# A change to a kernel

A Trainium2 kernel in raw Bass. Each change is traced through the code before it is run; then its result is given, and at the end why.

## The inputs

From the reference program:

~~~python
kernel_name = 'mk_cond_seq_d2_seqx_r4_c9cc2d'
~~~

The reference program's inputs, by name, type and shape:

~~~text
x: float32 [128, 64, 256]
itok_B_0_7: int32 [128]
itok_B_0_15: int32 [128]
L0_cond_Wi: float32 [8, 256, 1024]
L0_cond_bi: float32 [8, 1024]
L0_cond_Wo: float32 [8, 1024, 256]
L0_cond_bo: float32 [8, 256]
L0_cond_gamma: float32 [8, 256]
L0_cond_beta: float32 [8, 256]
L1_cond_down_W: float32 [64, 256]
L1_cond_down_b: float32 [64]
L1_cond_up_W: float32 [256, 64]
L1_cond_up_b: float32 [256]
L1_cond_expert_W: float32 [16, 64, 64]
L1_cond_expert_b: float32 [16, 64]
L1_cond_domain_emb: float32 [16, 64]
L1_cond_ln_gamma: float32 [256]
L1_cond_ln_beta: float32 [256]
~~~

## The kernel

This version passes the check below. Parts that the changes do not touch are left out, as marked.

~~~python
import concourse.bass as bass
from concourse import mybir
from contextlib import ExitStack
B, S, D = 128, 64, 256
E0, I = 8, 1024
E1, A = 16, 64
P = 128
KD, KI = D // P, I // P
TILES = B // 2 + E0 // 2
SLOTS = 2 * TILES
ENTRIES = E1 + 2
WCH, NCH = 512, 8
CHUNKS = E0 * NCH
QC = WCH // 2
FIRST_CHUNKS = NCH
SLOTS_W = 4
XS, HS, WS = 8.0, 8.0, 512.0
AS, CS = 8.0, 512.0
EPS0, EPS1 = 1e-12, 1e-5
# ... lines 20 to 30 stand in the diff
    ctx = ExitStack()
    with ctx:
        def sb(name, shape, dt=fp32):
            return ctx.enter_context(nc.sbuf_tensor(name, shape, dt))
        def pb(name, shape):
            return ctx.enter_context(nc.psum_tensor(name, shape, fp32))
        def sem(name):
            return ctx.enter_context(nc.semaphore(name))
        W = [sb(f"W{c}", [P, E0, 2, 2, QC], f16) for c in range(NCH)]
        w_flat = [w[:, :, :, :, :].rearrange("p e u r q -> p (e u r q)") for w in W]
        PLACE = 2 * WCH
        stage = sb("stage", [P, SLOTS_W, WCH])
        bo_t = sb("bo_t", [P, E0 * D])
        g_t = sb("g_t", [P, E0 * D])
        bi_c = sb("bi_c", [P, E0 * KI])
        gb_c = sb("gb_c", [P, E0 * 2 * KD])
        lng = sb("lng", [P, D])
        lnb = sb("lnb", [P, D])
        upT = sb("upT", [P, D])
        downT = sb("downT", [P, KD, 2, A])
        downb = sb("downb", [P, 1])
        ctab = sb("ctab", [P, ENTRIES, 2, D], f16)
# ... lines 53 to 56 left out
        x_nat = sb("x_nat", [P, 2, D])
        x_T = sb("x_T", [P, 2, KD, P])
        x_hi = sb("x_hi", [P, 2, KD, P], f16)
        x_lo = sb("x_lo", [P, 2, KD, P], f16)
        x_bo = sb("x_bo", [P, 2, D])
# ... lines 62 to 64 left out
        h_lo = sb("h_lo", [P, 2, KI, P], f16)
        st1 = sb("st1", [P, 9])
        mv1 = sb("mv1", [P, 2])
        rs1 = sb("rs1", [P, 1])
        z1 = sb("z1", [P, D])
        gb_tile = sb("gb_tile", [P, 2 * KD])
        yT = sb("yT", [P, KD, P])
        sel_tile = sb("sel_tile", [P, 2, P], f16)
        yg = sb("yg", [P, 2, D])
# ... lines 74 to 77 left out
        mv2 = sb("mv2", [P, 2])
        rs2 = sb("rs2", [P, 1])
        y = sb("y", [P, 2, D])
        neg_half = sb("neg_half", [P, 2])
        def home(c, place):
            return W[c][:, place, :, :, :].rearrange("p u r q -> p (u r q)").bitcast(fp32)
        first_stage = [home(m, E0 - 2) for m in range(FIRST_CHUNKS)]
        taken = [0] * NCH
        def early(c, *shape):
            n = shape[0] if len(shape) == 1 else shape[0] * shape[1]
            a = home(c, E0 - 1)[:, taken[c]:taken[c] + n]
            taken[c] += n
            return a if len(shape) == 1 else a.rearrange("p (a b) -> p a b", b=shape[1])
        ew = [early(0, E1 // 2, A), early(1, E1 // 2, A)]
        wt = [early(2, 8, A), yg[:, :, :].rearrange("p a (b c) -> p (a b) c", c=A)]
        embb = early(3, 4, GROUP)
        oh_all = early(3, 4, GROUP)
        sel9 = early(3, 4, GROUP)
        ones = early(3, P)
        rows9 = early(4, D)
        u_s = early(4, D)
        below = early(5, P)
        iota_r = early(5, SLOTS)
        at_slot = early(5, SLOTS)
        before = early(6, SLOTS)
        ahead = early(6, E0, E0)
        cube = early(6, E0, E0)
        iota_g = early(6, GROUP)
        rest = early(7, D)
# ... lines 107 to 114 stand in the diff
        cols = sb("cols", [P, 5])
        onehot = early(7, E0)
        two_pairs = early(7, E0)
        key = early(7, E0)
        count_i = early(7, E0).bitcast(i32)
        even_i = early(7, E0).bitcast(i32)
        place = early(7, E0)
        first = early(7, E0)
        where = early(7, E0)
        placed = early(7, E0)
        ord_f = early(7, E0)[0:1]
        slot = sb("slot", [P, 1])
        idx = sb("idx", [1, IDX_LEN], i32)
        p_h = [pb(f"p_h{n}", [P, KI, P]) for n in range(2)]
        p_o = pb("p_o", [P, 512])
        p_t = pb("p_t", [P, 512])
# ... lines 131 to 137 stand in the diff
        emb_in = sem("emb_in")
        rows_in = sem("rows_in")
        adapter_in = sem("adapter_in")
        bo_in = sem("bo_in")
        g_in = sem("g_in")
        ln_in = sem("ln_in")
        first_in = [sem(f"first_in{n}") for n in range(FIRST_CHUNKS)]
        w_in = [sem(f"w_in{n}") for n in range(SLOTS_W)]
        xnat_in = [sem(f"xnat_in{n}") for n in range(2)]
        xT_in = [sem(f"xT_in{n}") for n in range(2)]
        y_out = [sem(f"y_out{n}") for n in range(2)]
        CHUNK_READY, SRC_READY, TILE_READY, ALL_READY = 1, 2, 3, 4
# ... lines 150 to 152 left out
        sort_step = sem("sort_step")
# ... lines 154 to 162 left out
        idx_ready = sem("idx_ready")
        turned = sem("turned")
        wt_ready = sem("wt_ready")
        embb_ready = sem("embb_ready")
        u_summed = sem("u_summed")
        u_ready = sem("u_ready")
# ... lines 169 to 171 left out
        c_copied = sem("c_copied")
        c_hi = sem("c_hi")
        c_plain_hi = sem("c_plain_hi")
# ... lines 175 to 185 left out
        hhi_half = sem("hhi_half")
        hlo_half = sem("hlo_half")
# ... lines 188 to 190 left out
        mv1_done = sem("mv1_done")
        rs1_done = sem("rs1_done")
        z1_done = sem("z1_done")
        tr_done = sem("tr_done")
        gb_done = sem("gb_done")
        yT_done = sem("yT_done")
# ... lines 197 to 206 left out
        rs2_done = sem("rs2_done")
        z2_done = sem("z2_done")
# ... lines 209 to 211 left out
        def need(eng, s, value):
            if isinstance(value, int) and value <= 0:
                return
            eng.wait_ge(s, value)
        def index(eng, at, top):
            return nc.values_load(idx[0:1, bass.ds(at, 1)], engines=[eng.engine], min_val=0, max_val=top,
                                  skip_runtime_bounds_check_because="the sorting clips every index")
        def indices(eng, at, count, top):
            return nc.values_load_multi_w_load_instructions(
                idx[0:1, bass.ds(at, count)], engines=[eng.engine], min_val=0, max_val=top,
                skip_runtime_bounds_check_because="the sorting clips every index")[1]
        HALF = [slice(0, A), slice(A, 2 * A)]
        def own(parts_n):
            return a1_own[P - parts_n:P, :].rearrange("p (b s) -> p b s", s=S)[:, 0:4:3, :]
        def exists(i):
            return not isinstance(i, int) or 0 <= i < TILES
# ... lines 228 to 240 left out
        def loads(i, parity, each):
            n = 16 * each
            return ((i - parity) // 2 + 1) * n if isinstance(i, int) else (i - parity) * (n // 2) + n
        def w_loads(i, slot_n):
            if isinstance(i, int):
                return 16 * ((i - slot_n) // SLOTS_W + 1)
            return (i - slot_n) * (16 // SLOTS_W) + 16
        FIRST_ORDER = (0, 2, 1, 3, 4, 5, 6, 7)
# ... lines 249 to 267 stand in the diff
                    sp.dma_start(x_T[:, parity, :, S * n:S * n + S],
                                 t["xT"][bass.ds(b[n] * P, P), :].rearrange("p (k s) -> p k s", k=KD))\
                      .then_inc(xT_in[parity], 16)
            def load_natural(b, i, parity):
                need(sp, xbo_done, i - 1)
                for n in range(2):
                    sp.dma_start(x_nat[S * n:S * n + S, parity, :], t["x"][bass.ds(b[n] * S, S), :])\
                      .then_inc(xnat_in[parity], 16)
            def load_later(j, slot_n):
                if not isinstance(j, int) or j >= SLOTS_W:
                    sp.wait_ge(w_lo, j - (SLOTS_W - 1))
# ... lines 279 to 300 stand in the diff
            for j in range(AHEAD):
                load_later(j, j % SLOTS_W)
            sp.dma_start(g_t[:, :], t["gamma"].partition_broadcast(P)).then_inc(g_in, 16)
            for dst, name in ((lng, "ln_gamma"), (lnb, "ln_beta")):
                sp.dma_start(dst[:, :], t[name].partition_broadcast(P)).then_inc(ln_in, 16)
            sp.wait_ge(idx_ready, ALL_READY)
            def step(i, parity, weights):
# ... lines 308 to 312 left out
                if exists(i - 4):
                    sp.wait_ge(y_done, i - 3)
                    to = indices(sp, 2 * i + (IDX_DST - 8), 2, SLOTS - 1)
                    for n in range(2):
                        sp.dma_start(t["out"][bass.ds(to[n] * S, S), :], y[S * n:S * n + S, parity, :])\
                          .then_inc(y_out[parity], 16)
# ... lines 319 to 321 left out
            for n in range(2):
                sp.wait_ge(y_out[n], 16 * TILES)
        @block.gpsimd
        def _(pool):
# ... lines 326 to 336 left out
            pool.memset(neg_half[:, 0:1], -0.5).then_inc(const_ready, 1)
# ... lines 338 to 343 left out
            def link(ins):
                n_pool[0] += 1
                ins.then_inc(pool_step, 1)
                pool.wait_ge(pool_step, n_pool[0])
# ... lines 348 to 356 left out
            pool.wait_ge(emb_in, 2 * 16)
            def thrice(a):
                return a.unsqueeze(1).to_broadcast([a.shape[0], PARTS, a.shape[1]])
            link(pool.tensor_tensor(embb[HALF[0], 0:PARTS, 0:E1], thrice(exb[HALF[0], :]), thrice(emb[HALF[0], :]),
                                    ALU.add))
            link(pool.tensor_copy(embb[HALF[0], 0:PARTS, E1:E1 + 1], thrice(emb[HALF[0], 0:1])))
            pool.tensor_copy(embb[HALF[0], 0:PARTS, E1 + 1:E1 + 2], thrice(emb[HALF[0], E1 - 1:E1]))\
# ... lines 364 to 374 stand in the diff
                high = part_16[:, n * D:n * D + D]
                link(pool.tensor_copy(high, u_s[:, :] if n == 0 else rest[:, :]))
                at = slice(GROUP * n, GROUP * n + GROUP)
                link(pool.tensor_copy(parts[at, :], high[at, :]))
                if n == PARTS - 1:
                    pool.sem_inc(parts_ready, 1)
                else:
# ... lines 382 to 387 stand in the diff
                        pool.wait_ge(ln_in, 2 * 16)
                    pool.tensor_tensor(y[:, parity, :], y[:, parity, :], lng[:, :], ALU.mult).then_inc(zg_done, 1)
# ... lines 390 to 404 stand in the diff
                    need(pool, up_done, i - 3)
                    pool.tensor_copy(sel_tile[:, parity, :].rearrange("p (n s) -> p n s", n=2),
# ... lines 407 to 418 stand in the diff
            run(pool, step)
        @block.scalar
        def _(act):
# ... lines 422 to 427 stand in the diff
            for n in range(2):
                four = ph_flat[1][:, n * 4 * A:(n + 1) * 4 * A].rearrange("p (a b) -> p a b", b=A)
                nc.scalar.copy(wt[n].rearrange("p (a t) b -> p a t b", t=2),
                               four.unsqueeze(2).to_broadcast([P, 4, 2, A])).then_inc(wt_ready, 1)
            def copy_round(r, banks):
                for n in range(2):
                    act.wait_ge(c_round, 2 * r + n + 1)
# ... lines 435 to 451 stand in the diff
                act.wait_ge(s1_half, 2 * i + (half + 1))
                need(act, hlo_half, 2 * i + (half - 1))
                for c in range(half * KI // 2, (half + 1) * KI // 2):
                    ins = nc.scalar.activation(h[:, c, :], p_h[parity][:, c, :], ACT.Gelu,
                                               bias=bi_tile[:, parity, c:c + 1], scale=1.0 / (XS * WS))
                ins.then_inc(gelu_half, 1)
            def high_h(i, parity, half):
                cols_h = slice(half * KI // 2, (half + 1) * KI // 2)
                act.wait_ge(gelu_half, 2 * i + (half + 1))
                nc.scalar.activation(h_hi[:, parity, cols_h, :], h[:, cols_h, :], ACT.Copy, scale=HS)\
                    .then_inc(hhi_half, 1)
            def step(i, parity, weights):
                if weights:
                    act.wait_ge(w_in[weights[2]], w_loads(i, weights[2]))
                    high(weights[0], weights[1], stage[:, weights[2], :]).then_inc(w_hi, 1)
                if exists(i - 3):
# ... lines 468 to 473 stand in the diff
                        .then_inc(a1_hi, 1)
                if exists(i):
                    gelu(i, parity, 0)
                    high_h(i, parity, 0)
                    gelu(i, parity, 1)
                if isinstance(i, int) and i < 2:
                    copy_round(2 + i, [p_t[:, :], p_d[:, :]])
                if exists(i - 2):
                    act.wait_ge(tr_done, i - 1)
                    act.wait_ge(gb_done, i - 1)
                    for k in range(KD):
                        ins = nc.scalar.activation(yT[:, k, :], p_t[:, k * P:k * P + P], ACT.Identity,
                                                   bias=gb_tile[:, KD + k:KD + k + 1], scale=gb_tile[:, k:k + 1])
# ... lines 487 to 493 stand in the diff
            n_sort = [0]
            def link(ins):
                n_sort[0] += 1
                ins.then_inc(sort_step, 1)
                dve.wait_ge(sort_step, n_sort[0])
            v = nc.vector
            def wide(a):
                return a.unsqueeze(2).to_broadcast([a.shape[0], a.shape[1], E0])
# ... lines 502 to 517 stand in the diff
            link(v.tensor_tensor(tmp[:, 3:4], tmp[:, 2:3], tmp[:, 0:1], ALU.add))
            link(v.tensor_tensor(tmp[:, 2:3], tmp[:, 3:4], tmp[:, 1:2], ALU.add))
            link(v.tensor_scalar(cols[:, 2:3], tmp[:, 2:3], 2.0 * D, None, ALU.mult))
            dve.wait_ge(counted, 1)
            link(v.tensor_scalar(count_i[:, :], p_u[:, 0:E0], 1.0, None, ALU.add))
            link(v.tensor_scalar(even_i[:, :], count_i[:, :], 2 * B - 2, None, ALU.bitwise_and))
            link(v.tensor_copy(two_pairs[:, :], even_i[:, :]))
            link(v.scalar_tensor_tensor(key[:, :], two_pairs[:, :], float(E0), iota_e, ALU.mult, ALU.subtract))
            link(v.tensor_tensor(ahead[:, :, :], rows(key[:, :], E0), wide(key[:, :]), ALU.is_gt))
            link(v.tensor_reduce(place[:, :], ahead[:, :, :], AX.X, ALU.add))
# ... lines 528 to 534 stand in the diff
            dve.wait_ge(counted, 2)
            link(v.tensor_tensor(where[:, :], first[:, :], p_o[:, 0:E0], ALU.add))
            link(v.tensor_tensor(where[:, :], where[:, :], onehot[:, :], ALU.mult))
            link(v.tensor_reduce(slot[:, :], where[:, :], AX.X, ALU.add))
            v.tensor_scalar(at_slot[:, :], iota_r[:, :], slot[:, :], None, ALU.is_equal).then_inc(slots_ready, 1)
            v.tensor_scalar(before[:, :], iota_r[:, :], slot[:, :], None, ALU.is_gt).then_inc(cols_ready, 1)
            link(v.scalar_tensor_tensor(placed[:, :], place[:, :], float(PLACE), onehot[:, :], ALU.mult, ALU.mult))
            v.tensor_reduce(cols[:, 4:5], placed[:, :], AX.X, ALU.add).then_inc(cols_ready, 1)
            dve.wait_ge(src_row, 1)
            v.tensor_copy(idx[:, IDX_SRC:IDX_DST], p_t[0:1, 0:SLOTS]).then_inc(idx_ready, 1)
            iota_d = rows(iota_g[:, 0:ENTRIES], PARTS)
            v.tensor_scalar(oh_all[:, 0:PARTS, 0:ENTRIES], iota_d, tmp[:, 2:3], AS * CS, ALU.is_equal,
                            ALU.mult)\
                .then_inc(cols_ready, 1)
# ... lines 549 to 559 stand in the diff
                dve.wait_ge(xT_in[parity], loads(i, parity, 2))
                v.tensor_scalar(x_hi[:, parity, :, :], x_T[:, parity, :, :], XS, None, ALU.mult).then_inc(xhi_done, 1)
            def low_x(i, parity):
                dve.wait_ge(xhi_done, i + 1)
                v.scalar_tensor_tensor(x_lo[:, parity, :, :], x_T[:, parity, :, :], XS, x_hi[:, parity, :, :],
                                       ALU.mult, ALU.subtract).then_inc(x_split, 1)
            def low(out, place_n, staged):
                return v.scalar_tensor_tensor(W[out][:, bass.ds(place_n, 1), :, 1, :],
                                              staged.rearrange("p (a u q) -> p a u q", a=1, u=2),
                                              WS, W[out][:, bass.ds(place_n, 1), :, 0, :], ALU.mult, ALU.subtract)
            def low_round(r, banks):
                for n in range(2):
                    dve.wait_ge(c_hi, 2 * r + n + 1)
# ... lines 573 to 579 stand in the diff
                    low_x(0, 0)
# ... lines 581 to 600 stand in the diff
                v.scalar_tensor_tensor(h_lo[:, parity, cols_h, :], h[:, cols_h, :], HS, h_hi[:, parity, cols_h, :],
                                       ALU.mult, ALU.subtract).then_inc(hlo_half, 1)
            def step(i, parity, weights):
                if exists(i - 2):
                    dve.wait_ge(s2_done, i - 1)
                    dve.wait_ge(xbo_done, i - 1)
                    v.scalar_tensor_tensor(x_bo[:, parity, :], p_o[:, 0:D], 1.0 / (HS * WS), x_bo[:, parity, :],
                                           ALU.mult, ALU.add).then_inc(r1_done, 1)
                    dve.wait_ge(r1_done, i - 1)
# ... lines 610 to 617 stand in the diff
                    split_h(i - 1, 1 - parity, 1)
                if exists(i - 2):
                    dve.wait_ge(rs1_done, i - 1)
                    need(dve, tr_done, i - 2)
                    need(dve, yg_done, i - 2)
                    v.tensor_scalar(z1[:, :], x_bo[:, parity, :], mv1[:, 0:1], rs1[:, :], ALU.subtract, ALU.mult)\
                        .then_inc(z1_done, 1)
                if exists(i - 3):
# ... lines 626 to 638 stand in the diff
                    v.scalar_tensor_tensor(yg[:, 1 - parity, :], p_u[:, 0:D], 1.0 / (AS * CS), yg[:, 1 - parity, :],
                                           ALU.mult, ALU.add).then_inc(r2_done, 1)
# ... lines 641 to 660 stand in the diff
            mm(p_o[:, 0:E0], below[:, :], onehot[:, :], start=True, stop=True).then_inc(counted, 1)
            pe.wait_ge(expert_in, 2 * 16)
            pe.wait_ge(ident_ready, 1)
            for j in range(E1 // 2):
                two = ew[j // 4][HALF[0], 2 * (j % 4):2 * (j % 4) + 2, :].rearrange("p e o -> p (e o)")
                ins = nc.tensor.transpose(ph_flat[1][:, j * A:j * A + A], two, ident[HALF[0], 0:A])
            ins.then_inc(turned, 1)
            pe.wait_ge(slots_ready, 1)
            mm(p_t[0:1, 0:SLOTS], cols[:, 0:1], at_slot[:, :], start=True, stop=True).then_inc(src_row, 1)
            def c_tables(r, banks):
                for j in range(2 * r, 2 * r + 2):
                    for n in range(2):
                        both = wt[j // 4][HALF[n], 2 * (j % 4):2 * (j % 4) + 2, :].rearrange("p a b -> p (a b)")
# ... lines 674 to 682 stand in the diff
            ins.then_inc(tile_rows, 1)
            mm(p_o[:, 0:SLOTS], oh_all.rearrange("p a b -> p (a b)"), at_slot[:, :], start=True, stop=True)\
                .then_inc(sel_rows, 1)
# ... lines 686 to 698 stand in the diff
            def second_weights(place_reg, j):
                chunk, at = w_flat[NCH // 2 + j // 2], j % 2 * WCH
                return chunk[:, bass.ds(place_reg + at, D)], chunk[:, bass.ds(place_reg + (at + D), D)]
            def first_addresses(place_reg, cs):
                for k in range(KD):
# ... lines 704 to 710 left out
            def first_product(parity, place_reg, c):
                for k in range(KD):
# ... lines 713 to 715 left out
                    ins = mm(p_h[parity][:, c, :], lo, x_hi[:, parity, k, :], start=False, stop=(k == KD - 1))
                return ins
            def second_product(parity, place_reg, j):
                hi, lo = second_weights(place_reg, j)
                mm(p_o[:, 0:D], h_hi[:, parity, j, :], hi, start=(j == 0), stop=False)
                mm(p_o[:, 0:D], h_hi[:, parity, j, :], lo, start=False, stop=False)
                return mm(p_o[:, 0:D], h_lo[:, parity, j, :], hi, start=False, stop=(j == KI - 1))
# ... lines 723 to 728 stand in the diff
                def up():
                    need(pe, r2_done, i - 3)
                    pe.wait_ge(sel_done, i - 2)
                    mm(p_u[:, 0:D], sel_tile[:, 1 - parity, :], parts[:, :], start=True, stop=False)
                    pe.wait_ge(a1_lo, i - 2)
                    for n in range(2):
                        for part in range(2):
                            ins = mm(p_u[:, 0:D], a1s[:, n, :], up_weights(n, part), start=False,
                                     stop=(n == 1 and part == 1))
                    ins.then_inc(up_done, 1)
                def transpose():
                    pe.wait_ge(z1_done, i - 1)
                    for k in range(KD):
                        ins = nc.tensor.transpose(p_t[:, k * P:k * P + P], z1[:, k * P:k * P + P], ident[:, :])
# ... lines 743 to 754 stand in the diff
                            pe.wait_ge(w_first, c // 2 + 2)
                        if c in (1, 3, 5):
                            first_addresses(here, range(c + 1, c + 3))
                        ins = first_product(parity, here, c)
# ... lines 759 to 777 stand in the diff
                    pe.wait_ge(c_copied, 6)
                    c_tables(3, [p_t[:, :], p_d[:, :]])
                if isinstance(i, int) and i == 2:
                    pe.wait_ge(c_copied, 8)
                if isinstance(i, int) and i == 3:
                    pe.wait_ge(parts_ready, 1)
                    pe.wait_ge(c_plain, 1)
                    pe.wait_ge(idx_ready, ALL_READY)
                if exists(i - 1):
                    if isinstance(i, int) and i == 1:
                        pe.wait_ge(w_first, FIRST_CHUNKS)
                    elif weights:
                        pe.wait_ge(w_lo, i - 1)
                    else:
                        pe.wait_ge(w_lo, CHUNKS - FIRST_CHUNKS)
                    pe.wait_ge(hlo_half, 2 * i - 1)
                    need(pe, r1_done, i - 1)
                for j in range(KI):
                    if j == UP_AT and exists(i - 3):
                        up()
                    if j == TR_AT and exists(i - 2):
                        transpose()
                    if exists(i - 1):
                        if j == KI // 2:
                            pe.wait_ge(hlo_half, 2 * i)
                        ins = second_product(1 - parity, there, j)
# ... lines 804 to 810 stand in the diff
           L1_cond_expert_b, L1_cond_domain_emb, L1_cond_ln_gamma, L1_cond_ln_beta):
    import numpy as np
    import concourse.bacc as bacc
    from concourse.bass_utils import run_bass_kernel_spmd
    wi = np.asarray(L0_cond_Wi).reshape(E0, KD, P, I // WCH, WCH).transpose(0, 1, 3, 2, 4)
    wo = np.asarray(L0_cond_Wo).reshape(E0, NCH // 2, WCH // D, P, D).transpose(0, 1, 3, 2, 4)
    w = np.concatenate([wi.reshape(E0, NCH // 2, P, WCH), wo.reshape(E0, NCH // 2, P, WCH)], axis=1)
# ... lines 818 to 850 left out
~~~

## The check

Each version is built for the chip and then run in the instruction-level simulator with its race detector on. The run must end, and the outputs must be finite and agree with the reference within bounds. A version can fail by a data race, a semaphore race, a deadlock, NaN or inf, wrong values, a read of memory that it has not written, or a refusal by the build. The simulator fills memory that was never written with NaN and refuses most reads of bytes that still belong to an earlier tile. The race detector takes semaphore waits and drains, with what follows from them, as order. Queue order serves between TensorE's matmuls and transposes, except in the row-tile case below; on another engine it does not order a compute instruction's write after an earlier compute instruction's read, whatever the distance. It also counts as data races, when nothing orders them, two engines on one PSUM bank and 32-partition quadrant, reads included; two matmuls from different row tiles of one tiling mode into one bank and quadrant; and two Pool instructions in which different Q7 cores both read or both write the same 16 partitions, the cores being counted from each operand's start partition. A wait on an engine's compute instruction covers its earlier compute instructions. Most reads of SBUF or PSUM bytes last written under another tensor's name are refused, padding included.

## Change 1, to the kernel above

~~~diff
--- before.py
+++ after.py
@@ -20,11 +20,11 @@
 LEAD = NCH
 STEPS = TILES + 4
 GROUP, PARTS = 32, 3
-IDX_SRC, IDX_DST, IDX_DOM = 0, SLOTS, 2 * SLOTS
-IDX_POS = 3 * SLOTS
-IDX_EXP = IDX_POS + TILES
-IDX_CHUNK = IDX_EXP + TILES
-IDX_LEN = IDX_CHUNK + CHUNKS
+IDX_SRC, IDX_DST = 0, SLOTS
+IDX_EXP = 2 * SLOTS + 2
+IDX_CHUNK = IDX_EXP + TILES + 2
+IDX_PE = IDX_CHUNK + CHUNKS
+IDX_LEN = IDX_PE + 4 * STEPS
 def build(nc, t):
     fp32, f16, i32 = mybir.dt.float32, mybir.dt.float16, mybir.dt.int32
     ALU, ACT, AX = mybir.AluOpType, mybir.ActivationFunctionType, mybir.AxisListType
@@ -107,8 +107,7 @@
         exb = early(6, E1)
         emb = early(6, E1)
         part_16 = home(0, E0 - 2).bitcast(f16)
-        row = h_lo[0:1, :, :, :].rearrange("p a c q -> p (a c q)").bitcast(fp32)[:, 0:4 * SLOTS]\
-            .rearrange("p (t e) -> p t e", e=SLOTS)
+        row, empty = early(6, SLOTS)[0:1], early(7, SLOTS)[0:1]
         tok_i = sb("tok_i", [P, 2], i32)
         tok = sb("tok", [P, 2])
         tmp = sb("tmp", [P, 4])
@@ -131,7 +130,7 @@
         p_d = pb("p_d", [P, 512])
         p_u = pb("p_u", [P, 512])
         ph_flat = [p[:, :, :].rearrange("p c q -> p (c q)") for p in p_h]
-        tok_in = sem("tok_in")
+        tok_in = [sem(f"tok_in{n}") for n in range(2)]
         cols_in = sem("cols_in")
         expert_in = sem("expert_in")
         up_in = sem("up_in")
@@ -249,19 +248,18 @@
         @block.sync
         def _(sp):
             AHEAD = 2
-            sp.dma_start(tok_i[:, 0:1], t["itok0"].rearrange("(p a) -> p a", a=1)).then_inc(tok_in, 16)
-            sp.dma_start(tok_i[:, 1:2], t["itok1"].rearrange("(p a) -> p a", a=1)).then_inc(tok_in, 16)
+            for n in range(2):
+                sp.dma_start(tok_i[:, n:n + 1], t[f"itok{n}"].rearrange("(p a) -> p a", a=1)).then_inc(tok_in[n], 16)
             for n in range(2):
                 sp.dma_start(ew[n][HALF[0], :, :], t["expert_W"][:, n * E1 // 2:(n + 1) * E1 // 2, :])\
                   .then_inc(expert_in, 16)
             for n in range(2):
                 sp.dma_start(upT[HALF[n], :], t["up_W"]).then_inc(up_in, 16)
-            sp.dma_start(exb[HALF[0], :], t["expert_b"]).then_inc(emb_in, 16)
-            sp.dma_start(emb[HALF[0], :], t["emb"]).then_inc(emb_in, 16)
-            sp.dma_start(rows9[0:E0, :], t["beta"].rearrange("(e d) -> e d", d=D)).then_inc(rows_in, 16)
-            sp.dma_start(rows9[E0:E0 + 1, :], t["up_b"].rearrange("(a d) -> a d", a=1)).then_inc(rows_in, 16)
-            sp.dma_start(bi_c[:, :], t["bi"]).then_inc(cols_in, 16)
-            sp.dma_start(gb_c[:, :], t["gb"]).then_inc(cols_in, 16)
+            for n in range(2):
+                half = HALF[n]
+                for k in range(KD):
+                    sp.dma_start(downT[:, k, n, :], t["down_W"][k * P:k * P + P, :]).then_inc(adapter_in, 16)
+                sp.dma_start(downb[half, :], t["down_b"].rearrange("(p a) -> p a", a=1)).then_inc(adapter_in, 16)
             def load_turned(b, i, parity):
                 need(sp, x_split, i - 1)
                 for n in range(2):
@@ -279,22 +277,15 @@
                 c = index(sp, IDX_CHUNK + FIRST_CHUNKS + j, CHUNKS - 1)
                 sp.dma_start(stage[:, slot_n, :], t["w"][bass.ds(c * P, P), :]).then_inc(w_in[slot_n], 16)
             sp.wait_ge(idx_ready, CHUNK_READY)
-            def load_first(m):
-                c = index(sp, IDX_CHUNK + m, CHUNKS - 1)
-                sp.dma_start(first_stage[m], t["w"][bass.ds(c * P, P), :]).then_inc(first_in[m], 16)
-            for m in FIRST_ORDER[:4]:
-                load_first(m)
+            def load_first(chunks, of):
+                for c, m in zip(chunks, of):
+                    sp.dma_start(first_stage[m], t["w"][bass.ds(c * P, P), :]).then_inc(first_in[m], 16)
+            chunks = indices(sp, IDX_CHUNK, FIRST_CHUNKS // 2, CHUNKS - 1)
+            load_first([chunks[m] for m in FIRST_ORDER[:4]], FIRST_ORDER[:4])
+            load_first(indices(sp, IDX_CHUNK + FIRST_CHUNKS // 2, FIRST_CHUNKS // 2, CHUNKS - 1), FIRST_ORDER[4:])
             sp.wait_ge(idx_ready, SRC_READY)
             b = [indices(sp, 2 * i + IDX_SRC, 2, B - 1) for i in range(2)]
-            load_turned(b[0], 0, 0)
             load_turned(b[1], 1, 1)
-            for m in FIRST_ORDER[4:]:
-                load_first(m)
-            for n in range(2):
-                half = HALF[n]
-                for k in range(KD):
-                    sp.dma_start(downT[:, k, n, :], t["down_W"][k * P:k * P + P, :]).then_inc(adapter_in, 16)
-                sp.dma_start(downb[half, :], t["down_b"].rearrange("(p a) -> p a", a=1)).then_inc(adapter_in, 16)
             load_natural(b[0], 0, 0)
             load_natural(b[1], 1, 1)
             sp.dma_start(bo_t[:, :], t["bo"].partition_broadcast(P)).then_inc(bo_in, 16)
@@ -364,11 +355,10 @@
                 .then_inc(embb_ready, 1)
             pool.wait_ge(idx_ready, TILE_READY)
             pool.wait_ge(cols_in, 2 * 16)
-            def gather_bi(i, parity):
-                e = index(pool, i + IDX_EXP, E0 - 1)
+            def gather_bi(e, i, parity):
                 need(pool, gelu_half, 2 * i - 2)
                 pool.tensor_copy(bi_tile[:, parity, :], bi_c[:, bass.ds(e * KI, KI)]).then_inc(bi_done, 1)
-            gather_bi(0, 0)
+            gather_bi(index(pool, IDX_EXP, E0 - 1), 0, 0)
             pool.wait_ge(u_ready, 1)
             pool.wait_ge(w_first, 1)
             for n in range(PARTS):
@@ -382,6 +372,12 @@
                     link(pool.tensor_tensor(rest[:, :], u_s[:, :] if n == 0 else rest[:, :], high, ALU.subtract))
             pool.wait_ge(bo_in, 16)
             def step(i, parity, weights):
+                e_before, _, e_here, e_next = indices(pool, i + (IDX_EXP - 2), 4, E0 - 1)
+                if exists(i - 2):
+                    pool.wait_ge(mv1_done, i - 1)
+                    pool.tensor_tensor(rs1[:, :], mv1[:, 1:2], neg_half[:, 0:1], ALU.pow).then_inc(rs1_done, 1)
+                    need(pool, yT_done, i - 2)
+                    pool.tensor_copy(gb_tile[:, :], gb_c[:, bass.ds(e_before * 2 * KD, 2 * KD)]).then_inc(gb_done, 1)
                 if exists(i - 4):
                     pool.wait_ge(z2_done, i - 3)
                     if isinstance(i, int) and i == 4:
@@ -390,15 +386,10 @@
                     pool.wait_ge(zg_done, i - 3)
                     pool.tensor_tensor(y[:, parity, :], y[:, parity, :], lnb[:, :], ALU.add).then_inc(y_done, 1)
                 if exists(i - 2):
-                    pool.wait_ge(mv1_done, i - 1)
-                    pool.tensor_tensor(rs1[:, :], mv1[:, 1:2], neg_half[:, 0:1], ALU.pow).then_inc(rs1_done, 1)
-                    e = index(pool, i + (IDX_EXP - 2), E0 - 1)
-                    need(pool, yT_done, i - 2)
-                    pool.tensor_copy(gb_tile[:, :], gb_c[:, bass.ds(e * 2 * KD, 2 * KD)]).then_inc(gb_done, 1)
                     if isinstance(i, int) and i == 2:
                         pool.wait_ge(g_in, 16)
                     pool.wait_ge(z1_done, i - 1)
-                    pool.tensor_tensor(yg[:, parity, :], z1[:, :], g_t[:, bass.ds(e * D, D)], ALU.mult)\
+                    pool.tensor_tensor(yg[:, parity, :], z1[:, :], g_t[:, bass.ds(e_before * D, D)], ALU.mult)\
                         .then_inc(yg_done, 1)
                     if isinstance(i, int) and i == 2:
                         pool.wait_ge(sel_ready, 1)
@@ -407,12 +398,11 @@
                                      sel[:, bass.ds(2 * i - 4, 2)].unsqueeze(2).to_broadcast([P, 2, S]))\
                         .then_inc(sel_done, 1)
                 if exists(i):
-                    e = index(pool, i + IDX_EXP, E0 - 1)
                     pool.wait_ge(xnat_in[parity], loads(i, parity, 2))
-                    pool.tensor_tensor(x_bo[:, parity, :], x_nat[:, parity, :], bo_t[:, bass.ds(e * D, D)],
+                    pool.tensor_tensor(x_bo[:, parity, :], x_nat[:, parity, :], bo_t[:, bass.ds(e_here * D, D)],
                                        ALU.add).then_inc(xbo_done, 1)
                 if exists(i + 1):
-                    gather_bi(i + 1, 1 - parity)
+                    gather_bi(e_next, i + 1, 1 - parity)
                 if exists(i - 3):
                     pool.wait_ge(mv2_done, i - 2)
                     pool.tensor_tensor(rs2[:, :], mv2[:, 1:2], neg_half[:, 0:1], ALU.pow).then_inc(rs2_done, 1)
@@ -422,6 +412,12 @@
             def high(out, place_n, staged):
                 return nc.scalar.activation(W[out][:, bass.ds(place_n, 1), :, 0, :],
                                             staged.rearrange("p (a u q) -> p a u q", a=1, u=2), ACT.Copy, scale=WS)
+            act.dma_start(exb[HALF[0], :], t["expert_b"]).then_inc(emb_in, 16)
+            act.dma_start(emb[HALF[0], :], t["emb"]).then_inc(emb_in, 16)
+            act.dma_start(rows9[0:E0, :], t["beta"].rearrange("(e d) -> e d", d=D)).then_inc(rows_in, 16)
+            act.dma_start(rows9[E0:E0 + 1, :], t["up_b"].rearrange("(a d) -> a d", a=1)).then_inc(rows_in, 16)
+            act.dma_start(bi_c[:, :], t["bi"]).then_inc(cols_in, 16)
+            act.dma_start(gb_c[:, :], t["gb"]).then_inc(cols_in, 16)
             act.wait_ge(const_ready, 6)
             nc.scalar.activation(neg_half[:, 1:2], neg_half[:, 0:1], ACT.Gelu)
             act.wait_ge(turned, 1)
@@ -435,17 +431,23 @@
                     nc.scalar.activation(ctab[:, 4 * r + n:4 * r + n + 3:2, 0, :],
                                          banks[n].rearrange("p (a d) -> p a d", d=D), ACT.Copy, scale=CS)\
                         .then_inc(c_hi, 1)
-            copy_round(0, [ph_flat[0][:, 0:WCH], ph_flat[0][:, WCH:2 * WCH]])
+            act.wait_ge(idx_ready, SRC_READY)
+            b = indices(act, IDX_SRC, 2, B - 1)
+            for n in range(2):
+                act.dma_start(x_T[:, 0, :, S * n:S * n + S],
+                              t["xT"][bass.ds(b[n] * P, P), :].rearrange("p (k s) -> p k s", k=KD))\
+                   .then_inc(xT_in[0], 16)
+            both = [ph_flat[1][:, 0:WCH], ph_flat[1][:, WCH:2 * WCH]]
+            copy_round(0, both)
             for n, m in enumerate(FIRST_ORDER):
                 act.wait_ge(first_in[m], 16)
                 high(m, 0, first_stage[m]).then_inc(w_first_hi, 1)
-                if n == 3:
-                    act.wait_ge(up_in, 2 * 16)
-                    nc.scalar.activation(ctab[:, E1:ENTRIES, 0, :], upT[:, :].unsqueeze(1).to_broadcast([P, 2, D]),
-                                         ACT.Copy, scale=CS).then_inc(c_plain_hi, 1)
-                    act.wait_ge(u_summed, 1)
-                    nc.scalar.copy(u_s[:, :], ph_flat[1][:, WCH:WCH + D]).then_inc(u_ready, 1)
-                    copy_round(1, [ph_flat[1][:, 0:WCH], ph_flat[1][:, WCH:2 * WCH]])
+            act.wait_ge(up_in, 2 * 16)
+            nc.scalar.activation(ctab[:, E1:ENTRIES, 0, :], upT[:, :].unsqueeze(1).to_broadcast([P, 2, D]),
+                                 ACT.Copy, scale=CS).then_inc(c_plain_hi, 1)
+            copy_round(1, both)
+            act.wait_ge(u_summed, 1)
+            nc.scalar.copy(u_s[:, :], p_t[:, D:2 * D]).then_inc(u_ready, 1)
             def gelu(i, parity, half):
                 if half == 0:
                     act.wait_ge(bi_done, i + 1)
@@ -468,6 +470,8 @@
                     act.wait_ge(down_done, i - 2)
                     need(act, up_done, i - 3)
                     need(act, a1_lo, i - 3)
+                    if isinstance(i, int) and i == 3:
+                        act.wait_ge(adapter_in, 6 * 16)
                     nc.scalar.activation(a1[:, :], p_d[:, 0:P], ACT.Gelu, bias=downb[:, :]).then_inc(a1_done, 1)
                     act.wait_ge(a1_done, i - 2)
                     nc.scalar.activation(own(P), a1[:, :].rearrange("p (n s) -> p n s", n=2), ACT.Copy, scale=AS)\
@@ -487,7 +491,6 @@
                     ins.then_inc(yT_done, 1)
                 if exists(i):
                     high_h(i, parity, 1)
-            act.wait_ge(adapter_in, 6 * 16)
             run(act, step, NCH)
         @block.vector
         def _(dve):
@@ -502,16 +505,19 @@
             def rows(a, n):
                 return a.unsqueeze(1).to_broadcast([a.shape[0], n, a.shape[1]])
             iota_e = iota_g[:, 0:E0]
+            link(v.memset(idx[:, :], 0))
             dve.wait_ge(iota_ready, 7)
             v.tensor_scalar(ident[:, :], below[:, :], 0.0, None, ALU.is_equal).then_inc(ident_ready, 1)
             dve.wait_ge(ident_ready, 1)
             link(v.tensor_scalar(below[:, :], below[:, :], 0.0, None, ALU.is_gt))
-            dve.wait_ge(tok_in, 32)
-            link(v.tensor_copy(tok[:, :], tok_i[:, :]))
+            dve.wait_ge(tok_in[0], 16)
+            link(v.tensor_copy(tok[:, 0:1], tok_i[:, 0:1]))
             link(v.tensor_scalar(tmp[:, 0:1], tok[:, 0:1], 0.0, float(E0), ALU.is_lt, ALU.mult))
             link(v.tensor_tensor(tmp[:, 1:2], tok[:, 0:1], tmp[:, 0:1], ALU.add))
             link(v.tensor_scalar(cols[:, 3:4], tmp[:, 1:2], 0.0, float(E0 - 1), ALU.max, ALU.min))
             v.tensor_scalar(onehot[:, :], iota_e, cols[:, 3:4], None, ALU.is_equal).then_inc(onehot_ready, 1)
+            dve.wait_ge(tok_in[1], 16)
+            link(v.tensor_copy(tok[:, 1:2], tok_i[:, 1:2]))
             link(v.tensor_scalar(tmp[:, 2:3], tok[:, 1:2], -1.0, float(E1), ALU.max, ALU.min))
             link(v.tensor_scalar(tmp[:, 0:1], tmp[:, 2:3], 0.0, float(E1 + 1), ALU.is_lt, ALU.mult))
             link(v.tensor_scalar(tmp[:, 1:2], tmp[:, 2:3], float(E1), None, ALU.is_ge))
@@ -528,7 +534,7 @@
             link(v.tensor_tensor(cube[0:1, :, :], rows(place[0:1, :], E0), wide(iota_e[0:1, :]), ALU.is_equal))
             link(v.tensor_tensor(cube[0:1, :, :], cube[0:1, :, :], rows(iota_e[0:1, :], E0), ALU.mult))
             link(v.tensor_reduce(ord_f[:, :], cube[0:1, :, :], AX.X, ALU.add))
-            v.scalar_tensor_tensor(idx[:, IDX_CHUNK:IDX_LEN].rearrange("a (e c) -> a e c", c=NCH), wide(ord_f[:, :]),
+            v.scalar_tensor_tensor(idx[:, IDX_CHUNK:IDX_PE].rearrange("a (e c) -> a e c", c=NCH), wide(ord_f[:, :]),
                                    float(NCH), rows(iota_e[0:1, :], E0), ALU.mult, ALU.add).then_inc(idx_ready, 1)
             link(v.tensor_tensor(cube[:, :, :], ahead[:, :, :], rows(two_pairs[:, :], E0), ALU.mult))
             link(v.tensor_reduce(first[:, :], cube[:, :, :], AX.X, ALU.add))
@@ -549,11 +555,14 @@
             v.tensor_scalar(oh_all[:, 0:PARTS, ENTRIES:ENTRIES + E0], rows(onehot[:, :], PARTS), AS * CS, None,
                             ALU.mult).then_inc(cols_ready, 1)
             dve.wait_ge(tile_rows, 1)
-            v.tensor_copy(idx[:, IDX_DOM:IDX_POS], p_d[0:1, 0:SLOTS]).then_inc(sort_step, 1)
+            pe_idx = idx[:, IDX_PE:IDX_LEN].rearrange("a (t r) -> a t r", r=4)
+            v.tensor_copy(pe_idx[:, 3:TILES + 3, 2:4], p_d[0:1, 0:SLOTS].rearrange("a (t n) -> a t n", n=2))\
+                .then_inc(sort_step, 1)
             by_tile = p_d[0:1, SLOTS:3 * SLOTS].rearrange("a (r t n) -> a r t n", r=2, n=2)
             v.tensor_copy(idx[:, IDX_EXP:IDX_EXP + TILES], by_tile[:, 0, :, 0]).then_inc(sort_step, 1)
-            v.tensor_copy(idx[:, IDX_POS:IDX_POS + TILES], by_tile[:, 1, :, 0]).then_inc(sort_step, 1)
-            n_sort[0] += 3
+            for n in range(2):
+                v.tensor_copy(pe_idx[:, n:TILES + n, 1 - n], by_tile[:, 1, :, 0]).then_inc(sort_step, 1)
+            n_sort[0] += 4
             dve.wait_ge(sort_step, n_sort[0])
             dve.sem_inc(idx_ready, 1)
             def high_x(i, parity):
@@ -573,7 +582,7 @@
                     e = slice(4 * r + n, 4 * r + n + 3, 2)
                     v.scalar_tensor_tensor(ctab[:, e, 1, :], banks[n].rearrange("p (a d) -> p a d", d=D), CS,
                                            ctab[:, e, 0, :], ALU.mult, ALU.subtract).then_inc(c_copied, 1)
-            low_round(0, [ph_flat[0][:, 0:WCH], ph_flat[0][:, WCH:2 * WCH]])
+            both = [ph_flat[1][:, 0:WCH], ph_flat[1][:, WCH:2 * WCH]]
             for n, m in enumerate(FIRST_ORDER):
                 if n == 2:
                     high_x(0, 0)
@@ -581,20 +590,21 @@
                 dve.wait_ge(w_first_hi, n + 1)
                 low(m, 0, first_stage[m]).then_inc(w_first, 1)
                 if n == 3:
+                    low_round(0, both)
                     high_x(1, 1)
                     low_x(1, 1)
             dve.wait_ge(c_plain_hi, 1)
             v.scalar_tensor_tensor(ctab[:, E1:ENTRIES, 1, :], rows(upT[:, :], 2), CS, ctab[:, E1:ENTRIES, 0, :],
                                    ALU.mult, ALU.subtract).then_inc(c_plain, 1)
-            low_round(1, [ph_flat[1][:, 0:WCH], ph_flat[1][:, WCH:2 * WCH]])
+            low_round(1, both)
             dve.wait_ge(sel_rows, 1)
             v.tensor_copy(sel[:, :], p_o[:, 0:SLOTS]).then_inc(sel_ready, 1)
             dve.wait_ge(dst_rows, 1)
-            link(v.tensor_tensor(row[:, 0, :], iota_r[0:1, :], p_u[0:1, SLOTS:2 * SLOTS], ALU.subtract))
-            link(v.tensor_scalar(row[:, 1, :], p_u[0:1, 0:SLOTS], -1.0, 1.0, ALU.mult, ALU.add))
-            link(v.scalar_tensor_tensor(row[:, 2, :], row[:, 0, :], float(B), row[:, 1, :], ALU.add, ALU.mult))
-            link(v.tensor_tensor(row[:, 3, :], row[:, 2, :], p_u[0:1, 2 * SLOTS:3 * SLOTS], ALU.add))
-            v.tensor_copy(idx[:, IDX_DST:IDX_DOM], row[:, 3, :]).then_inc(idx_ready, 1)
+            link(v.tensor_tensor(row, iota_r[0:1, :], p_u[0:1, SLOTS:2 * SLOTS], ALU.subtract))
+            link(v.tensor_scalar(empty, p_u[0:1, 0:SLOTS], -1.0, 1.0, ALU.mult, ALU.add))
+            link(v.scalar_tensor_tensor(row, row, float(B), empty, ALU.add, ALU.mult))
+            v.tensor_tensor(idx[:, IDX_DST:2 * SLOTS], row, p_u[0:1, 2 * SLOTS:3 * SLOTS], ALU.add)\
+                .then_inc(idx_ready, 1)
             def split_h(i, parity, half):
                 cols_h = slice(half * KI // 2, (half + 1) * KI // 2)
                 dve.wait_ge(hhi_half, 2 * i + (half + 1))
@@ -610,8 +620,12 @@
                     v.bn_stats(st1[:, 0:6], x_bo[:, parity, :]).then_inc(st1_done, 1)
                     dve.wait_ge(st1_done, i - 1)
                 split_x = exists(i + 1) and not (isinstance(i, int) and i == 0)
-                if split_x:
-                    high_x(i + 1, 1 - parity)
+                if exists(i - 4):
+                    dve.wait_ge(rs2_done, i - 3)
+                    if not isinstance(i, int) or i >= 6:
+                        dve.wait_ge(y_out[parity], loads(i - 6, parity, 2))
+                    v.tensor_scalar(y[:, parity, :], yg[:, parity, :], mv2[:, 0:1], rs2[:, :],
+                                    ALU.subtract, ALU.mult).then_inc(z2_done, 1)
                 if exists(i - 2):
                     v.bn_aggr(mv1[:, :], st1[:, :]).then_inc(mv1_done, 1)
                 if exists(i - 1):
@@ -626,13 +640,12 @@
                     dve.wait_ge(a1_hi, i - 2)
                     v.scalar_tensor_tensor(own(S), a1[S:P, :].rearrange("p (n s) -> p n s", n=2), AS, own(S),
                                            ALU.mult, ALU.subtract).then_inc(a1_lo, 1)
+                if split_x:
+                    high_x(i + 1, 1 - parity)
+                    low_x(i + 1, 1 - parity)
                 if weights:
                     dve.wait_ge(w_hi, i + 1)
                     low(weights[0], weights[1], stage[:, weights[2], :]).then_inc(w_lo, 1)
-                if exists(i):
-                    split_h(i, parity, 0)
-                if isinstance(i, int) and i < 2:
-                    low_round(2 + i, [p_t[:, :], p_d[:, :]])
                 if exists(i - 3):
                     dve.wait_ge(up_done, i - 2)
                     dve.wait_ge(yg_done, i - 2)
@@ -641,20 +654,18 @@
                     dve.wait_ge(r2_done, i - 2)
                     v.bn_stats(st2[:, 0:6], yg[:, 1 - parity, :]).then_inc(st2_done, 1)
                     dve.wait_ge(st2_done, i - 2)
-                if split_x:
-                    low_x(i + 1, 1 - parity)
+                if exists(i):
+                    split_h(i, parity, 0)
+                if isinstance(i, int) and i < 2:
+                    low_round(2 + i, [p_t[:, :], p_d[:, :]])
                 if exists(i - 3):
                     v.bn_aggr(mv2[:, :], st2[:, :]).then_inc(mv2_done, 1)
-                    dve.wait_ge(rs2_done, i - 2)
-                    if not isinstance(i, int) or i >= 5:
-                        dve.wait_ge(y_out[1 - parity], loads(i - 5, 1 - parity, 2))
-                    v.tensor_scalar(y[:, 1 - parity, :], yg[:, 1 - parity, :], mv2[:, 0:1], rs2[:, :],
-                                    ALU.subtract, ALU.mult).then_inc(z2_done, 1)
             run(dve, step, NCH)
         @block.tensor
         def _(pe):
             mm = nc.tensor.matmul
-            DOWN_AT, UP_AT, TR_AT = 2, 1, 3
+            DOWN_AT, UP_AT, TR_AT = 1, 1, 3
+            PLACE_TOP, DOMAIN_TOP = (E0 - 1) * PLACE, (ENTRIES - 1) * 2 * D
             pe.wait_ge(onehot_ready, 1)
             pe.wait_ge(iota_ready, 7)
             mm(p_u[:, 0:E0], ones[:, :], onehot[:, :], start=True, stop=True).then_inc(counted, 1)
@@ -674,9 +685,6 @@
                         ins = mm(banks[n][:, (j % 2) * D:(j % 2) * D + D], both, upT[HALF[n], :], start=True, stop=True)
                         if j == 2 * r + 1:
                             ins.then_inc(c_round, 1)
-            pe.wait_ge(wt_ready, 2)
-            pe.wait_ge(up_in, 2 * 16)
-            c_tables(0, [ph_flat[0][:, 0:WCH], ph_flat[0][:, WCH:2 * WCH]])
             pe.wait_ge(cols_ready, 4)
             for n, c in enumerate((2, 3, 4)):
                 ins = mm(p_d[0:1, n * SLOTS:n * SLOTS + SLOTS], cols[:, c:c + 1], at_slot[:, :], start=True, stop=True)
@@ -686,13 +694,19 @@
             mm(p_u[0:1, 0:SLOTS], cols[:, 1:2], at_slot[:, :], start=True, stop=True)
             mm(p_u[0:1, SLOTS:2 * SLOTS], cols[:, 1:2], before[:, :], start=True, stop=True)
             mm(p_u[0:1, 2 * SLOTS:3 * SLOTS], cols[:, 0:1], at_slot[:, :], start=True, stop=True).then_inc(dst_rows, 1)
+            pe.wait_ge(wt_ready, 2)
+            pe.wait_ge(up_in, 2 * 16)
+            both = [ph_flat[1][:, 0:WCH], ph_flat[1][:, WCH:2 * WCH]]
+            c_tables(0, both)
             pe.wait_ge(embb_ready, 1)
             pe.wait_ge(pool_step, 7)
             pe.wait_ge(rows_in, 2 * 16)
-            mm(ph_flat[1][:, WCH:WCH + D], embb[HALF[0], :, :].rearrange("p a b -> p (a b)"), upT[HALF[0], :],
+            mm(p_t[:, D:2 * D], embb[HALF[0], :, :].rearrange("p a b -> p (a b)"), upT[HALF[0], :],
                start=True, stop=False)
-            mm(ph_flat[1][:, WCH:WCH + D], sel9[0:E0 + 1, :, :].rearrange("p a b -> p (a b)"), rows9[0:E0 + 1, :],
+            mm(p_t[:, D:2 * D], sel9[0:E0 + 1, :, :].rearrange("p a b -> p (a b)"), rows9[0:E0 + 1, :],
                start=False, stop=True).then_inc(u_summed, 1)
+            pe.wait_ge(c_copied, 2)
+            c_tables(1, both)
             def first_weights(place_reg, c, k):
                 chunk, at = w_flat[k * 2 + c // 4], c % 4 // 2 * WCH + c % 2 * P
                 return chunk[:, bass.ds(place_reg + at, P)], chunk[:, bass.ds(place_reg + (at + QC), P)]
@@ -723,6 +737,8 @@
             def step(i, parity, weights):
                 def down():
                     pe.wait_ge(yT_done, i - 2)
+                    if isinstance(i, int) and i == 3:
+                        pe.wait_ge(adapter_in, 6 * 16)
                     for k in range(KD):
                         ins = mm(p_d[:, 0:P], downT[:, k, :, :], yT[:, k, :], start=(k == 0), stop=(k == KD - 1))
                     ins.then_inc(down_done, 1)
@@ -743,12 +759,14 @@
                     ins.then_inc(tr_done, 1)
                 def up_weights(n, part):
                     return ctab_flat[:, bass.ds(domains[n] + part * D, D)]
+                there, here, *domains = [
+                    nc.s_assert_within(r, 0, top, skip_runtime_bounds_check_because="the sorting clips every index")
+                    for r, top in zip(indices(pe, 4 * i + IDX_PE, 4, DOMAIN_TOP), 2 * [PLACE_TOP] + 2 * [DOMAIN_TOP])]
                 if exists(i):
-                    here = index(pe, i + IDX_POS, (E0 - 1) * PLACE)
                     first_addresses(here, range(2))
                     pe.wait_ge(x_split, i + 1)
-                    if isinstance(i, int) and i < 2:
-                        pe.wait_ge(c_copied, 2 * i + 2)
+                    if isinstance(i, int) and i == 1:
+                        pe.wait_ge(c_copied, 4)
                 for c in range(KI):
                     if exists(i):
                         if isinstance(i, int) and i == 0 and c in (0, 4):
@@ -759,19 +777,15 @@
                         if c % (KI // 2) == KI // 2 - 1:
                             ins.then_inc(s1_half, 1)
                     if exists(i - 1):
-                        if c == 0:
-                            there = index(pe, i + (IDX_POS - 1), (E0 - 1) * PLACE)
                         if c in (2, 4):
                             second_addresses(there, range(2 * c - 4, 2 * c))
                     if c == DOWN_AT and exists(i - 3):
                         down()
-                        domains = indices(pe, 2 * i + (IDX_DOM - 6), 2, (ENTRIES - 1) * 2 * D)
                         for n in range(2):
                             for part in range(2):
                                 pe.lower_ap(up_weights(n, part))
                 if isinstance(i, int) and i == 0:
                     pe.wait_ge(u_ready, 1)
-                    c_tables(1, [ph_flat[1][:, 0:WCH], ph_flat[1][:, WCH:2 * WCH]])
                     pe.wait_ge(idx_ready, TILE_READY)
                     c_tables(2, [p_t[:, :], p_d[:, :]])
                 if isinstance(i, int) and i == 1:
@@ -804,7 +818,6 @@
                         if j == KI - 1:
                             ins.then_inc(s2_done, 1)
             pe.wait_ge(idx_ready, TILE_READY)
-            pe.wait_ge(adapter_in, 6 * 16)
             run(pe, step)
 def kernel(x, itok_B_0_7, itok_B_0_15, L0_cond_Wi, L0_cond_bi, L0_cond_Wo, L0_cond_bo, L0_cond_gamma,
            L0_cond_beta, L1_cond_down_W, L1_cond_down_b, L1_cond_up_W, L1_cond_up_b, L1_cond_expert_W,
~~~

### Trace

1. Hunks in order.
- Layout: TILES=68, SLOTS=136, STEPS=72; IDX_EXP=274, IDX_CHUNK=344, IDX_PE=408, IDX_LEN=696.
- `row`, `empty` move from h_lo to `early(6)`, `early(7)`.
- `tok_in` split in two.
- sp: adapter loads earlier; emb, rows, cols loads and tile 0's x_T load go to act; all first chunks issued before SRC_READY.
- pool: four indices per step; rs1/gb block above the y block.
- act: rounds 0 and 1 both in ph_flat[1]; u_s read from `p_t[:, D:2*D]`; adapter wait at i==3.
- dve: idx memset; pe_idx; low_round(0) at n==3; row in place; z2 moved to step i-4; x split, split_h reordered.
- pe: DOWN_AT=1; c_tables(0), (1) after dst_rows; u sum into p_t; four indices per step; c_copied wait at i=0 dropped.

2. Space in early. Each home holds 2·2·256 f16 = 512 fp32. early(6): 136+64+64+32+16+16=328, plus 136 = 464. early(7): 256, plus 136, plus 10·8 = 472. Both fit.

3. Lifetime of row and empty: place E0-1 of W[6], W[7]. Act's `high` for that place comes 55 or so steps later, behind `w_in`; sp's step loads follow `sp.wait_ge(idx_ready, ALL_READY)`, raised by the last dve reader of `row`. Ordered. Bytes stay under the name W6/W7, written before read.

4. Index ranges. pool reads i+272..i+275: i=0 starts at 272, i=71 ends at 346. Entries 272,273,342,343 come from the memset, 344..346 are chunk ids; order-0 expert·8+c can exceed 7, but the check is skipped and the value is unused (`exists` false). pe reads 408+4i..+3, last 695 <696. pe_idx: n=0 writes column 1 at t=tile (here), n=1 column 0 at t=tile+1 (there), domains at t=tile+3. These match the uses. The memset is linked, so later writes follow it. `n_sort += 4` matches 1+1+2 increments.

5. New operand: `tensor_tensor(idx[...], row, p_u...)` writes i32 into SBUF, one PSUM input; values are small integers. In-place `row, row` is an exact overlap in one instruction. Legal.

6. Act queue, deadlock? act waits const_ready, turned, then SRC_READY, which needs src_row from pe, issued before any wait on act. copy_round(0) needs c_round 1,2: pe c_tables(0) needs cols_ready 4 (dve, before tile_rows wait) and wt_ready (act, earlier). dve low_round(0) at n==3 needs c_hi 2. pe then waits embb_ready (pool, emb_in from act's DMAs), u sum, `c_copied` 2, c_tables(1). act: highs, copy_round(1), u_s. dve low_round(1) needs c_hi 4. pool waits u_ready, then w_first. pe step 0 waits u_ready after first products, which need only x_split and w_first. No cycle.

7. ph_flat[1]. Transposes write it, act copies into wt, pe waits `wt_ready` 2 before c_tables(0). Act reads bank n, dve reads after c_hi. But act reads bank 1 while dve reads bank 0: different banks. c_tables(1) waits `c_copied` 2. Tile 1's products into p_h[1] wait `c_copied` 4. p_h[0] is no longer used by a round, so the dropped i=0 wait is unneeded.

8. p_t, the new PSUM use. pe writes `p_t[:, D:2*D]` in the bank that dve reads with `tensor_copy(idx[:, IDX_SRC:IDX_DST], p_t[0:1, 0:SLOTS]).then_inc(idx_ready, 1)`. Is the write ordered after that read? pe earlier runs `pe.wait_ge(cols_ready, 4)`. Printed dve increments of cols_ready: `before` (1), cols[:,4:5] (2), then after the p_t read oh_all (3) and the second oh_all (4). Four in total, so the wait covers the dve's earlier p_t read. A further increment in an unseen line is not shown; oh_all's matmul into p_o needs both oh_all writes under this wait, which agrees with four. Closed. Act reads p_t after u_summed; c_tables(2) into p_t waits u_ready. Act's read at D:2D and dve's reads of p_t: low_round(2) comes after c_hi. Fine.

9. Row tiles. c_tables(0): n=0 uses partitions 0..63 into bank 0, n=1 partitions 64..127 into bank 1: separate banks. The u sum: 64-row operand then 9-row operand into p_t, both starting at partition 0, same row tile position; earlier p_t matmul is full-array. The transposes into ph_flat[1] bank 0 (columns 0..511, rows 0..63) are finished by wt_ready. c_tables(1) rewrites the same bank from the same tile.

10. p_u, p_o, p_d. dve reads p_u for row; pe's up at i=3 waits ALL_READY. p_o read for `sel` now after low_round(1); pe writes p_o at i=1 after hlo_half 1, a later dve instruction. p_d reads precede TILE_READY.

11. down at c==1 writes p_d. At i=3: waits yT_done 1; c_copied 8 waited at i=2. Previous reader a1 Gelu of tile i-4 is in act step i-1, before yT in that step, covered by yT_done i-2. With DOWN_AT 1, only position changes. Act reads p_d after down_done.

12. mv2/rs2. dve step i: z2 of tile i-4 waits rs2_done i-3 (pool step i-1, i=4: 1). pool rs2 at step i-1 waits mv2_done from dve's step i-1 end. No cycle. dve's bn_aggr to mv2 at step i end overwrites mv2 read by z2 earlier in step i: covered? `dve.wait_ge(st2_done, i-2)` waits a later dve instruction, covering z2. At i=71 the last aggr is i=70, i=71 has exists(68) false: fine. Pool's read of old mv2 is covered by rs2_done. pool write of rs2 at step i waits mv2_done i-2, after z2. Closed.

13. yg. z2 at step i reads `yg[:, parity]` (tile i-4). pool step i writes `yg[:, parity]` for tile i-2 after `z2_done` i-3 and z1_done i-1, later dve. Closed. i=2 write of yg[:,0] and i=3 of yg[:,1] alias wt[1], read by c_tables(2),(3) at pe steps 0,1; z1_done follows s2_done of tile 0, later on pe.

14. y. z2 waits y_out[parity] loads(i-6): i=6: 32 for tile 0's store (issued at sp step 4, parity 0). i=7: loads(1,1,2)=32. Right. Pool's earlier y accesses precede the store.

15. pool order. Step i: rs1 waits mv1_done i-1; dve produces it after z2, which needs only pool step i-1. rs1 overwrite versus z1 read of the previous tile: pool waited z1_done last step. mv1 overwrite versus z1's earlier read: r1_done wait covers it.

16. x_hi. high_x(i+1) overwrites x_hi[1-parity], read by tile i-1's first product at pe step i-1. split_h(i-1,...,1) earlier waits hhi_half 2i, following s1_half 2i. Ordered, more strongly than before. x_hi versus low_x's earlier read: xhi/other self-waits intervene. xhi_done counts stay in tile order. Cycle: pe step i+1 needs x_split i+2, made in dve step i earlier than before.

17. split_h(i,0) now follows the up_done i-2 wait. pe step i: `hlo_half 2i-1` is from dve step i-1; `up()` at j=1 waits a1_lo (earlier on dve), sel_done from pool step i-1. Act gelu(i,half 0) needs hlo 2i-1, half 1 needs 2i (split_h(i-1,1), early in dve step i). up needs nothing of split_h(i,0). h_lo[parity] write versus tile i-2's second product: s2_done i-1. r2 writes yg[1-parity]; fine. At i=0,1, low_round follows split_h as before.

18. x_T tile 0 by act: xT_in[0] 32 from act's two DMAs; sp's tile 2 load waits x_split 1, so the counts cannot mix. adapter_in waits 96 = 6 loads. tok waits are each on one DMA. act reading idx with `indices`: the Trainium skill does not say it is limited to any engine. Concurrent dve writes to idx touch other entries; pool's reads of 272..346 and pe's follow TILE_READY, dst writes cover 136..271.

19. Register pressure from four indices inside the loop cannot be counted from the printed lines.

20. Forecast. No certain fault found. The riskiest new access is pe's write to `p_t[:, D:2*D]` beside dve's read of the same bank, closed by `pe.wait_ge(cols_ready, 4)`. The version is expected to pass.

Verdict before the run: it passes the check (chance of passing: 62 in 100).

### Result

The version passed the check. It also gave the right result on a Trainium2 chip.

## Why change 1 passed

A near version failed with a data race:

~~~text
RaceCondition: Single-core race (core 0)
WRITE(h_lo) without proper synchronization with prior op READ(h_lo) which is DVE instruction #64, but this WRITE is only synchronized with DVE instructions through #63.
Prior Instruction I-3061 : DVE TensorCopy wait:S[sort_step]>=36 out=[dt.int32@idx_set+136:[[696, 1], [1, 136]]] in=[dt.float32@h_lo_set+408:[[1024, 1], [1, 136]]]  update:S[idx_ready]++1
[cut]
~~~

From that version to this one:

~~~diff
--- before.py
+++ after.py
@@ -108,6 +108,5 @@
         emb = early(6, E1)
         part_16 = home(0, E0 - 2).bitcast(f16)
-        row = h_lo[0:1, :, :, :].rearrange("p a c q -> p (a c q)").bitcast(fp32)[:, 0:4 * SLOTS]\
-            .rearrange("p (t e) -> p t e", e=SLOTS)
+        row, empty = early(6, SLOTS)[0:1], early(7, SLOTS)[0:1]
         tok_i = sb("tok_i", [P, 2], i32)
         tok = sb("tok", [P, 2])
@@ -602,9 +601,9 @@
             v.tensor_copy(sel[:, :], p_o[:, 0:SLOTS]).then_inc(sel_ready, 1)
             dve.wait_ge(dst_rows, 1)
-            link(v.tensor_tensor(row[:, 0, :], iota_r[0:1, :], p_u[0:1, SLOTS:2 * SLOTS], ALU.subtract))
-            link(v.tensor_scalar(row[:, 1, :], p_u[0:1, 0:SLOTS], -1.0, 1.0, ALU.mult, ALU.add))
-            link(v.scalar_tensor_tensor(row[:, 2, :], row[:, 0, :], float(B), row[:, 1, :], ALU.add, ALU.mult))
-            link(v.tensor_tensor(row[:, 3, :], row[:, 2, :], p_u[0:1, 2 * SLOTS:3 * SLOTS], ALU.add))
-            v.tensor_copy(idx[:, IDX_DST:2 * SLOTS], row[:, 3, :]).then_inc(idx_ready, 1)
+            link(v.tensor_tensor(row, iota_r[0:1, :], p_u[0:1, SLOTS:2 * SLOTS], ALU.subtract))
+            link(v.tensor_scalar(empty, p_u[0:1, 0:SLOTS], -1.0, 1.0, ALU.mult, ALU.add))
+            link(v.scalar_tensor_tensor(row, row, float(B), empty, ALU.add, ALU.mult))
+            v.tensor_tensor(idx[:, IDX_DST:2 * SLOTS], row, p_u[0:1, 2 * SLOTS:3 * SLOTS], ALU.add)\
+                .then_inc(idx_ready, 1)
             def split_h(i, parity, half):
                 cols_h = slice(half * KI // 2, (half + 1) * KI // 2)
~~~

The tightest spot is the scratch for destination indices. In the near version `row` aliases partition 0 of `h_lo`. I-3061 reads `row[:, 3, :]`, fp32 408..543, which is f16 816..1087. The write is likely `split_h(i - 1, 1 - parity, 1)` at i=1, which covers f16 512..1023.

The last `link` covers DVE only through #63. The copy, #64, raises only `idx_ready`. The deciding rule is the check's: outside TensorE, queue order does not order a compute instruction's write after an earlier compute instruction's read. Whether this pair would harm a chip is not run.

The original kernel had the same alias. There `high_x(i + 1, 1 - parity)` stood ahead of that split and waited on `xT_in[0]` at 64. That count likely comes from tile 2's load, issued after `sp.wait_ge(idx_ready, ALL_READY)` in lines left out. This change moves `high_x` below the split, so that order is lost.

`row, empty = early(6, SLOTS)[0:1], early(7, SLOTS)[0:1]` removes the alias. The arithmetic uses two rows, partly in place; the homes fill to 464 and 472. Those bytes are next written by the weights of place E0-1, likely loaded in sp's steps behind ALL_READY, which the last reader of `row` raises.

The trace in hindsight. Step 3 decided it, though step 20 ranked `p_t` as riskiest and no step saw why `row` had to leave `h_lo`.

False details:
- Step 6, "need only x_split and w_first": pe also waits `idx_ready` TILE_READY before `run`.
- Step 10, "now after low_round(1)": the `sel` read already followed it.
- Step 15, "needs only pool step i-1": from i=6, z2 also waits `y_out[parity]`.

None of them changes the outcome.

Steps 3 and 18 rested on left-out sp step lines and `run`; step 8 assumed no unseen `cols_ready` increment. The result settles the register doubt of step 19 and act's use of `indices` in step 18.

To carry over. When instructions are reordered within a VectorE step, check each scratch that aliases a buffer the loop later writes: name the wait that orders its last read before that write, since a moved wait on another engine or a DMA may have been the only cover.
